# A change to a kernel

A Trainium2 kernel in raw Bass. Each change is traced through the code before it is run; then its result is given, and at the end why.

## The inputs

From the reference program:

~~~python
kernel_name = 'mk_cond_seq_d2_seqx_r4_622d43'
~~~

The reference program's inputs, by name, type and shape:

~~~text
x: float32 [8, 256, 512]
itok_B_17_1546: int32 [8]
itok_B_1_2: int32 [8]
_lenS: int32 [8]
L0_cond_Wq: float32 [512, 512]
L0_cond_Wk: float32 [512, 512]
L0_cond_Wv: float32 [512, 512]
L0_cond_Wp: float32 [512, 512]
L0_cond_bp: float32 [512]
L0_cond_cW1: float32 [512, 2048]
L0_cond_cb1: float32 [2048]
L0_cond_cW2: float32 [2048, 512]
L0_cond_cb2: float32 [512]
L0_cond_mW1: float32 [1024, 2048]
L0_cond_mb1: float32 [2048]
L0_cond_mW2: float32 [2048, 512]
L0_cond_mb2: float32 [512]
L1_cond_W_down: float32 [3, 512, 256]
L1_cond_b_down: float32 [3, 256]
L1_cond_W_up: float32 [3, 256, 512]
L1_cond_b_up: float32 [3, 512]
L1_cond_ln_w: float32 [3, 512]
L1_cond_ln_b: float32 [3, 512]
~~~

## The kernel

This version passes the check below. Parts that the changes do not touch are left out, as marked.

~~~python
from contextlib import ExitStack
import concourse.bass as bass
from concourse import mybir
F32 = mybir.dt.float32
F32R = mybir.dt.float32r
I32 = mybir.dt.int32
ACT = mybir.ActivationFunctionType
ALU = mybir.AluOpType
AX_X = mybir.AxisListType.X
P = 128
LN_EPS = 1e-5
KB = 1024
def build(nc, x, codes, experts, Wq, Wk, Wv, Wp, bp, cW1, cb1, cW2, cb2, mW1, mb1, mW2, mb2,
          W_down, b_down, W_up, b_up, ln_w, ln_b, out):
    B, T, V = x.shape
    H = cW1.shape[1]
    E, _, BN = W_down.shape
    SEQ = 2
    TB = SEQ * T
    NB = B // SEQ
    NBAT = NB // 2
# ... lines 22 to 26 left out
    NQ = H // (2 * P)
    QB = 3 * NQ
    RB = 2 * NQ
    EW = KT * BN
    x_rows = x.rearrange("b t v -> (b t) v")
    out_rows = out.rearrange("b t v -> (b t) v")
    cw1 = cW1.rearrange("(k p) n -> p k n", p=P)
    mw1 = mW1.rearrange("(k p) n -> p k n", p=P)
    cw2 = cW2.rearrange("(c p) n -> p c n", p=P)
    mw2 = mW2.rearrange("(c p) n -> p c n", p=P)
    square = [w.rearrange("(k p) n -> p k n", p=P) for w in (Wq, Wk, Wv, Wp)]
    down_v = W_down.rearrange("e (k p) n -> p (e k) n", p=P)
    up_v = W_up.rearrange("e (k p) n -> p (e k) n", p=P)
    bdown_v = b_down.rearrange("e (m p) -> (e m) p", p=P)
    row_of = lambda a: a.rearrange("(o b) -> o b", o=1)
    ln_v = (ln_w, ln_b)
    bup_v = b_up.rearrange("e (k p) -> (e k) p", p=P)
# ... lines 44 to 49 stand in the diff
    for _, n in BIAS:
        offs.append(at_row)
        at_row += n // P
    NROW = at_row
    BP, CB1, CB2, MB1, MB2 = offs
    with ExitStack() as ctx:
        sb = lambda name, shape, dt=F32: ctx.enter_context(nc.sbuf_tensor(name, shape, dt))
        sem = lambda name: ctx.enter_context(nc.semaphore(name))
        arena = sb("arena", [P, 220 * 256])
        base = nc.sbuf_base - 220 * KB
        at = lambda name, off, shape, dt=F32: nc.alloc_sbuf_tensor_at(name, shape, dt, offset=base + off)
        X0, Y0, W1H, W1R, W2R, SB0, ACC0, R0, S0 = (k * KB for k in (0, 56, 112, 144, 152, 160, 184, 200, 216))
# ... lines 62 to 81 left out
        veps = sb("veps", [P, TT])
        rstd = sb("rstd", [P, TT])
        mhalf = sb("mhalf", [P, TT])
        ssum = sb("ssum", [P, 2 * TT])
        nmean = sb("nmean", [P, 2 * TT])
        ssq = sb("ssq", [P, 2 * TT])
        warm = sb("warm", [P, 1])
        ta_hi = at("ta_hi", X0, [P, 7, 2, TB], F32R)
        ta_lo = at("ta_lo", X0 + 28 * KB, [P, 7, 2, TB], F32R)
        tc_hi = at("tc_hi", Y0, [P, 7, 2, TB], F32R)
        tc_lo = at("tc_lo", Y0 + 28 * KB, [P, 7, 2, TB], F32R)
        hid_hi = [at(f"hid_hi{i}", o, [P, 2, 2, 2, TB], F32R) for i, o in enumerate((Y0, X0))]
        hid_lo = [at(f"hid_lo{i}", o + 16 * KB, [P, 2, 2, 2, TB], F32R) for i, o in enumerate((Y0, X0))]
        w2_hi = [at(f"w2_hi{i}", o + 32 * KB, [P, 2, 2, V], F32R) for i, o in enumerate((Y0, X0))]
# ... lines 96 to 101 stand in the diff
        w2_raw = at("w2_raw", W2R, [P, 2, 2, V])
        sbc = at("sbc", SB0, [P, 3, 4, TB])
        acc = at("acc", ACC0, [P, KT, 2 * TB])
        xf = at("xf", R0, [P, 2, KT, TB])
        xs = at("xs", W1H + 16 * KB, [P, 2, KT, TB])
        x_hi = at("x_hi", X0, [P, 2, KT, TB], F32R)
        x_lo = at("x_lo", X0 + 16 * KB, [P, 2, KT, TB], F32R)
        y_hi = [at(f"y_hi{i}", o, [P, KT, TB], F32R) for i, o in enumerate((X0 + 32 * KB, Y0 + 32 * KB))]
        y_lo = [at(f"y_lo{i}", o, [P, KT, TB], F32R) for i, o in enumerate((X0 + 40 * KB, Y0 + 40 * KB))]
        probs = at("probs", X0 + 48 * KB, [P, 2, TT, T])
        aw_hi = [at(f"aw_hi{i}", Y0 + o * KB, [P, KT * V], F32R) for i, o in enumerate((0, 16))]
        aw_lo = [at(f"aw_lo{i}", Y0 + o * KB, [P, KT * V], F32R) for i, o in enumerate((8, 24))]
        pT_hi = [at(f"pT_hi{i}", o, [P, SEQ, TS * T], F32R) for i, o in enumerate((Y0 + 48 * KB, SB0))]
        pT_lo = [at(f"pT_lo{i}", o, [P, SEQ, TS * T], F32R) for i, o in enumerate((Y0 + 52 * KB, SB0 + 4 * KB))]
        vv_hi = [at(f"vv_hi{i}", o, [P, TT, V], F32R) for i, o in enumerate((W1H, SB0 + 8 * KB))]
        vv_lo = [at(f"vv_lo{i}", o, [P, TT, V], F32R) for i, o in enumerate((W1H + 8 * KB, SB0 + 16 * KB))]
        ao = at("ao", ACC0, [P, 2, KT, TB])
        x_raw = at("x_raw", W2R, [P, TT, V])
        sjunk = at("sjunk", X0 + 24 * KB, [P, 5, 2, V])
        t_f = at("t_f", W2R, [P, 2, 2, TB])
        wq_raw = at("wq_raw", W1R, [P, KT, V])
        wk_raw = at("wk_raw", Y0 + 32 * KB, [P, KT, V])
        wv_raw = at("wv_raw", ACC0, [P, KT, V])
        wp_raw = at("wp_raw", ACC0 + 8 * KB, [P, KT, V])
        wt_hi = [at(f"wt_hi{i}", X0 + 16 * i * KB, [P, KT, V], F32R) for i in range(3)]
        wt_lo = [at(f"wt_lo{i}", X0 + (16 * i + 8) * KB, [P, KT, V], F32R) for i in range(3)]
        wp_hi = at("wp_hi", SB0, [P, KT, V], F32R)
        wp_lo = at("wp_lo", SB0 + 8 * KB, [P, KT, V], F32R)
        bias_rows = at("bias_rows", SB0 + 16 * KB, [P, P])
        e_raw = [at(f"e_raw{k}", o, [P, 2, EW]) for k, o in enumerate((W1R, W2R, X0 + 48 * KB))]
        pair = lambda name, off, shape, size: (at(name + "h", off, shape, F32R), at(name + "l", off + size * KB, shape, F32R))
        e_at = {o: pair(f"e{k}", o, [P, SEQ, EW], 8) for k, o in enumerate((SB0, R0, Y0, Y0 + 16 * KB))}
        e_dn = [e_at[o] for o in (SB0, SB0, R0, SB0)]
        e_up = [e_at[o] for o in (R0, R0, Y0, Y0 + 16 * KB)]
        xp = [pair(f"xp{k}", o, [P, KT, TB], 8) for k, o in enumerate((W1H, Y0, Y0 + 32 * KB, W1H))]
        h3 = [pair(f"h3{k}", o, [P, MT, TB], 4) for k, o in enumerate((X0 + 48 * KB, X0 + 32 * KB, W1H + 16 * KB,
                                                                      SB0 + 16 * KB))]
        gel = [at(f"gel{k}", o, [P, MT, TB]) for k, o in enumerate((S0, X0 + 40 * KB, W1H + 24 * KB, S0))]
        ln_p = [at(f"ln_p{k}", o, [P, SEQ, 2, V]) for k, o in enumerate((W2R, Y0, Y0 + 48 * KB, X0))]
        def z_tile(pp, t):
            return acc[:, t, pp * TB:(pp + 1) * TB]
        ps = [ctx.enter_context(nc.psum_tensor(f"bank{i}", [P, 512], F32)) for i in range(8)]
# ... lines 144 to 150 stand in the diff
        w2_in = [sem(f"w2_in{s}") for s in range(2)]
        e_in = [[sem(f"e_in{t}_{s}") for s in range(2)] for t in range(3)]
        pre_in = [sem(f"pre_in{s}") for s in range(3)]
        pre_out = [sem(f"pre_out{s}") for s in range(3)]
        ln_in = [sem(f"ln_in{s}") for s in range(2)]
        stored = [sem(f"stored{s}") for s in range(2)]
        wtr_mm, fold_mm, bias_mm, v_mm, s_mm, pT_mm, down_mm, up_mm, l2_mm = (sem(n) for n in (
            "wtr_mm", "fold_mm", "bias_mm", "v_mm", "s_mm", "pT_mm", "down_mm", "up_mm",
            "l2_mm"))
        tr_mm, y_mm, pv_mm, x_h, ao_done = ([sem(f"{n}{k}") for k in range(KT)] for n in ("tr_mm", "y_mm", "pv_mm", "x_h", "ao_done"))
        z_done = [sem(f"z_done{p}") for p in range(2)]
        p1_mm, p2_mm, p3_mm, p4_mm, p5_mm, p6_mm, p7_mm = (sem(f"p{i}_mm") for i in range(1, 8))
        wtr_hi, wp_h, fold_hi, y_h, v_h, pT_h, exp_done, w1_h1, w1_h2, w2_h, e_h, xp_h, h3_h, t_hi = (
            sem(n) for n in ("wtr_hi", "wp_h", "fold_hi", "y_h", "v_h", "pT_h", "exp_done", "w1_h1",
                             "w1_h2", "w2_h", "e_h", "xp_h", "h3_h", "t_hi"))
        wtr_lo, wp_l, fold_lo, x_l, y_l, v_l, pT_l, w1_l1, w1_l2, w2_l, e_l, xp_l, h3_l, t_lo = (
            sem(n) for n in ("wtr_lo", "wp_l", "fold_lo", "x_l", "y_l", "v_l", "pT_l", "w1_l1", "w1_l2", "w2_l",
                             "e_l", "xp_l", "h3_l", "t_lo"))
        s1_done, s2_done, s5_done, c11_done, c12_done, c22_done, c21_done = (sem(n) for n in (
            "s1_done", "s2_done", "s5_done", "c11_done", "c12_done", "c22_done", "c21_done"))
        g_done = {k: sem(f"g{k}_done") for k in ("11", "12", "22", "21")}
        hid_h = {k: sem(f"hid_h{k}") for k in ("11", "12", "22", "21")}
        hid_l = {k: sem(f"hid_l{k}") for k in ("11", "12", "22", "21")}
        s_step, t_step, evac, resid_done, clip_done = (sem(n) for n in (
            "s_step", "t_step", "evac", "resid_done", "clip_done"))
        consts, iotas, ident_ready, bias_ready, ids_step, ids_ready, cb_step = (sem(n) for n in (
            "consts", "iotas", "ident_ready", "bias_ready", "ids_step", "ids_ready", "cb_step"))
        max_done, nmax_done, rinv_done, probs_done = (sem(n) for n in (
            "max_done", "nmax_done", "rinv_done", "probs_done"))
        sum_done, nmean_done, ssq_done = sem("sum_done"), sem("nmean_done"), sem("ssq_done")
        st_done, ag_done, ve_done, rstd_done, z_cent = (sem(n) for n in (
            "st_done", "ag_done", "ve_done", "rstd_done", "z_cent"))
# ... lines 183 to 188 stand in the diff
        T_NO = {n: k for k, n in enumerate(T_ORDER)}
        W_NO = {n: k for k, n in enumerate(("A11", "A12", "S1", "S2", "A22", "S3", "S4"))}
        BANKS = ((4, 5, 3), (0, 1, 2))
        TR_BANK, Y_BANK, S_BANK, V_BANK = (0, 0, 0, 4), (4, 4, 4, 0), (0, 0, 0, 4), (4, 4, 0, 4)
        E_STAGE = ((0, 0, 0, 0, 0, 0, 0, 0), (0, 0, 1, 1, 2, 2, 0, 0))
        E_LANDS = ((1, 1, 2, 2, 3, 3, 4, 4), (5, 5, 1, 1, 1, 1, 6, 6))
        E_RANK = ((0, 1, 2, 3, 4, 5, 6, 7), (0, 1, 4, 5, 2, 3, 6, 7))
        TILE = {"11": (0, 0, 0), "12": (0, 1, 1), "22": (1, 1, 2), "21": (1, 0, 3)}
        def mm3(dst, w_h, w_l, a_h, a_l, start, stop, **kw):
            nc.tensor.matmul(dst, w_l, a_h, start=start, stop=False, **kw)
            nc.tensor.matmul(dst, w_h, a_h, start=False, stop=False, **kw)
            return nc.tensor.matmul(dst, w_h, a_l, start=False, stop=stop, **kw)
        raws = ((wq_raw, wq_in), (wk_raw, wk_in), (wv_raw, wv_in))
        T_SEQ = ((0, 0), (1, 0), (0, 1), (1, 1), (0, 2), (1, 2), (0, 3), (1, 3), (2, 0), (2, 1), (2, 2), (2, 3))
        def load_weight_tile(queue, i, d):
            dst, landed = raws[i]
            cols = slice(d * P, (d + 1) * P)
            queue.dma_start(dst[:, :, cols], square[i][:, :, cols]).then_inc(landed[d], 16)
        def pe_prologue(pe):
# ... lines 208 to 210 left out
            def weight_tile(c):
# ... lines 212 to 216 left out
                for k in range(KT):
                    last = nc.tensor.transpose(ps[4 + c % 4][:, k * P:(k + 1) * P], src[:, k, d * P:(d + 1) * P],
                                               ident[:, :])
                last.then_inc(wtr_mm, 1)
            def fold_scores(d):
                pe.wait_ge(wtr_lo, 2 * d + 2)
                for m in range(KT):
                    last = mm3(ps[m][:, :], wt_hi[0][:, d, m * P:(m + 1) * P], wt_lo[0][:, d, m * P:(m + 1) * P],
                               wt_hi[1][:, d, :], wt_lo[1][:, d, :], d == 0, d == KT - 1)
                    if d == KT - 1:
                        last.then_inc(fold_mm, 1)
            def fold_values(m):
                for k in range(KT):
# ... lines 230 to 232 left out
                    last = mm3(ps[4 + m][:, :], wt_hi[2][:, k, m * P:(m + 1) * P], wt_lo[2][:, k, m * P:(m + 1) * P],
                               wp_hi[:, k, :], wp_lo[:, k, :], k == 0, k == KT - 1)
                last.then_inc(fold_mm, 1)
# ... lines 236 to 255 left out
        def pe_tr(pe, n, tiles=range(4)):
            pe.wait_ge(x_in, 16 * (n + 1))
            for k in (3, 0, 1, 2) if n == 2 else tiles:
# ... lines 259 to 267 left out
                for t in range(TT):
                    last = nc.tensor.transpose(ps[TR_BANK[n] + k][:, t * P:(t + 1) * P],
                                               x_raw[:, t, k * P:(k + 1) * P], ident[:, :])
                last.then_inc(tr_mm[k], 1)
        def pe_y(pe, n):
# ... lines 273 to 278 left out
            for k in range(KT):
# ... lines 280 to 282 left out
                for j in (2, 3, 0, 1) if n == 3 else range(KT):
# ... lines 284 to 291 left out
                    w = slice(k * V + j * P, k * V + (j + 1) * P)
                    last = mm3(ps[Y_BANK[n] + j][:, :], aw_hi[0][:, w], aw_lo[0][:, w], x_hi[:, i, k, :],
                               x_lo[:, i, k, :], k == 0, k == KT - 1)
                    if k == KT - 1:
                        last.then_inc(y_mm[j], 1)
        def pe_scores(pe, n):
            i = n % 2
            pe.wait_ge(y_l, 4 * n + 4)
            for t in range(TT):
# ... lines 301 to 305 left out
                elif n == 2:
                    pe.wait_ge(y_l, 12 + (2, 3, 0, 1).index(t) + 1)
# ... lines 308 to 311 left out
                seq = slice(t // TS * T, (t // TS + 1) * T)
                for k in range(KT):
                    last = mm3(ps[S_BANK[n] + t][:, 0:T], y_hi[i][:, k, t * P:(t + 1) * P],
                               y_lo[i][:, k, t * P:(t + 1) * P], x_hi[:, i, k, seq], x_lo[:, i, k, seq],
                               k == 0, k == KT - 1)
                last.then_inc(s_mm, 1)
        def pe_values(pe, n):
# ... lines 319 to 324 left out
            for t in range(TT):
# ... lines 326 to 334 left out
                for k in range(KT):
                    last = mm3(ps[V_BANK[n] + t][:, :], x_hi[:, i, k, t * P:(t + 1) * P],
                               x_lo[:, i, k, t * P:(t + 1) * P], aw_hi[1][:, k * V:(k + 1) * V],
                               aw_lo[1][:, k * V:(k + 1) * V], k == 0, k == KT - 1)
                last.then_inc(v_mm, 1)
        def pe_probs_T(pe, n):
            i = n % 2
            for b in range(SEQ):
# ... lines 343 to 347 left out
                for u in range(TS):
                    for s in range(TS):
                        last = nc.tensor.transpose(ps[2 * i + b][:, u * T + s * P:u * T + (s + 1) * P],
                                                   probs[:, i, b * TS + s, u * P:(u + 1) * P], ident[:, :])
                last.then_inc(pT_mm, 1)
        def pe_attend(pe, n):
            i = n % 2
            bank0 = 0 if i else 4
            for b in range(SEQ):
                pe.wait_ge(pT_l, 2 * n + b + 1)
                for e in range(KT):
# ... lines 359 to 362 left out
                    for u in range(TS):
                        w = b * TS + u
                        last = mm3(ps[bank0 + e][:, b * T:(b + 1) * T], vv_hi[i][:, w, e * P:(e + 1) * P],
                                   vv_lo[i][:, w, e * P:(e + 1) * P], pT_hi[i][:, b, u * T:(u + 1) * T],
                                   pT_lo[i][:, b, u * T:(u + 1) * T], u == 0, u == TS - 1)
                    if b == SEQ - 1:
                        last.then_inc(pv_mm[e], 1)
# ... lines 370 to 391 left out
        def pe_down(pe, n, parts=(0, 1)):
# ... lines 393 to 395 left out
            for m in parts:
# ... lines 397 to 404 left out
                for s in range(SEQ):
                    pe.wait_ge(e_l, 8 * bb + E_RANK[bb][4 * pp + s] + 1)
                    for k in range(KT):
                        if m == 0:
                            pe.wait_ge(xp_l, 4 * n + k + 1)
                        w = slice(k * BN + m * P, k * BN + (m + 1) * P)
                        last = mm3(ps[b0 + m][:, s * T:(s + 1) * T], d_hi[:, s, w], d_lo[:, s, w],
                                   p_hi[:, k, s * T:(s + 1) * T], p_lo[:, k, s * T:(s + 1) * T],
                                   k == 0, k == KT - 1)
                last.then_inc(down_mm, 1)
        def pe_up(pe, n):
# ... lines 416 to 436 left out
            for t in range(TT):
                s, tok = t // TS, slice(t * P, (t + 1) * P)
                pe.wait_ge(e_l, 8 * bb + E_RANK[bb][4 * pp + 2 + s] + 1)
                for m in range(MT):
                    w = slice(m * V, (m + 1) * V)
                    last = mm3(ps[b0 + t][:, :], t_hi3[:, m, tok], t_lo3[:, m, tok], u_hi[:, s, w],
                               u_lo[:, s, w], False, True, skip_group_check=True)
                last.then_inc(up_mm, 1)
        def pe_mlp(pe, b):
            def l1(i, bank, w, t, start):
                hi, lo = (tc_hi, tc_lo) if phase_of(i) == 2 else (ta_hi, ta_lo)
                which = phase_of(i) // 2
                if i in (0, 1, 2 * NQ, 2 * NQ + 1):
                    pe.wait_ge(t_lo, 14 * b + 7 * which + T_NO[t] + 1)
                for k in range(2):
                    last = mm3(ps[BANKS[i % 2][bank]][:, :], w1_hi[i % 2][:, W_NO[w], k, :],
                               w1_lo[i % 2][:, W_NO[w], k, :], hi[:, T_NO[t], k, :], lo[:, T_NO[t], k, :],
# ... lines 454 to 462 stand in the diff
                        pe.wait_ge(ao_done[0], 2 * b + 1 + i)
                    l1(i, 0, "A11", "B11", True).then_inc(p1_mm, 1)
                elif which == 2:
                    if i >= 2:
                        pe.wait_ge(c11_done, g - 1)
                    else:
# ... lines 469 to 475 stand in the diff
                        pe.wait_ge(ao_done[3 - i], 2 * b + 2)
                    l1(i, 2, "S1", "T1", True).then_inc(p5_mm, 1)
                else:
                    pe.wait_ge(s1_done, g + 1)
                    l1(i, 0, "S2", "T2", False).then_inc(p6_mm, 1)
# ... lines 481 to 487 stand in the diff
                    pe.wait_ge(c22_done, g + 1)
# ... lines 489 to 495 stand in the diff
                r = l2_of(b, i)
                reg, slot = phase_of(i) // 2, r % 2
                t, j = divmod(k, KT)
                if k == 0:
                    pe.wait_ge(w2_l, r + 1)
                    pe.wait_ge(hid_l["11"], r + 1)
                    pe.wait_ge(hid_l["21"], r + 1)
                elif k == KT:
                    pe.wait_ge(hid_l["12"], r + 1)
                    pe.wait_ge(hid_l["22"], r + 1)
                if 8 * (r - RB * b) + k >= 2:
# ... lines 507 to 509 left out
                for c in range(2):
                    w = slice(j * P, (j + 1) * P)
                    last = mm3(ps[6 + k % 2][:, :], w2_hi[reg][:, slot, c, w], w2_lo[reg][:, slot, c, w],
                               hid_hi[reg][:, slot, c, t, :], hid_lo[reg][:, slot, c, t, :], c == 0, c == 1)
                last.then_inc(l2_mm, 1)
# ... lines 515 to 517 left out
            for it in range(2, QB + 2):
                new, old, dn = it < QB, 2 <= it - 1 < QB, has_l2(it - 2)
                for step, which in enumerate((1, 2, 7, 5, 6, 4, 3)):
# ... lines 521 to 531 left out
        def pe_program(pe):
            pe_prologue(pe)
            for b in range(NBAT):
                pe_attention(pe, b)
                pe_mlp(pe, b)
            pe_down(pe, 2 * NBAT - 2)
            pe_down(pe, 2 * NBAT - 1)
            pe_up(pe, 2 * NBAT - 2)
            pe_up(pe, 2 * NBAT - 1)
        def act_copy(dst, src):
            return nc.scalar.activation(dst, src, ACT.Copy)
        def raw_blocks(i):
# ... lines 544 to 554 stand in the diff
                    for e in range(KT):
                        act.wait_ge(pv_mm[e], 2 * b + 1)
                elif b:
                    act.wait_ge(p3_mm, QB * b)
                    act.wait_ge(xd_out, 32 * b)
# ... lines 560 to 573 stand in the diff
            act.wait_ge(w2_in[r % 2], 16 * (r // 2) + 16)
            if r % RB >= 2:
                act.wait_ge(l2_mm, 8 * (r - 1))
            if i >= NQ:
                act.wait_ge(p3_mm, quad(b, 2 * NQ))
            act_copy(w2_hi[phase_of(i) // 2][:, r % 2, :, :], w2_raw[:, r % 2, :, :]).then_inc(w2_h, 1)
        def act_slot_free(act, b, i, key):
            j = i - 3
            if j < 0:
                return
            if phase_of(j) == 1:
                act.wait_ge(pre_out[j % 3], 16 * pre_count(b, j))
            else:
                act.wait_ge(hid_l[key], l2_of(b, j) + 1)
        def act_s(act, b, i, which):
            g = quad(b, i)
            landed, bank, tile, key, done = {1: (p1_mm, 0, 0, "11", s1_done), 2: (p6_mm, 0, 1, "12", s2_done),
# ... lines 591 to 605 left out
        def act_c21_copy(act, b, i):
            act_slot_free(act, b, i, "21")
            act.wait_ge(p4_mm, quad(b, i) + 1)
            act_copy(sbc[:, i % 3, 3, :], ps[BANKS[i % 2][0]][:, :]).then_inc(c21_done, 1)
        def act_gelu(act, b, i, key):
            g, r = quad(b, i), l2_of(b, i)
# ... lines 612 to 615 left out
            if key == "21" and phase_of(i) == 0:
                act_slot_free(act, b, i, key)
                act.wait_ge(p4_mm, g + 1)
                last = nc.scalar.activation(dst, ps[BANKS[i % 2][0]][:, :], ACT.Gelu, **kw)
                last.then_inc(c21_done, 1)
                act.wait_ge(c21_done, g + 1)
                return
            act.wait_ge({"11": c11_done, "12": c12_done, "22": c22_done, "21": c21_done}[key], g + 1)
            nc.scalar.activation(dst, dst, ACT.Gelu, **kw).then_inc(g_done[key], 1)
        def act_hid(act, b, i, key):
            r = l2_of(b, i)
            c, t, tile = TILE[key]
            reg = phase_of(i) // 2
            if key != "21" or reg:
                act.wait_ge(g_done[key], gelu_count(b, i, key))
            if r % NQ >= 2:
                act.wait_ge(l2_mm, 8 * (r - 2) + 4 + 4 * t)
            elif reg:
                act.wait_ge(p3_mm, quad(b, 2 * NQ))
# ... lines 635 to 641 stand in the diff
            1 for q in range(NQ, i + 1) if q % 3 == i % 3)
        def t_source(which, name):
            if which == 0:
                return ao[:, int(name[2]) - 1, 2 * (int(name[1]) - 1):2 * int(name[1]), :]
            tok = int(name[2]) - 1
            return acc[:, 2 * (int(name[1]) - 1):2 * int(name[1]), tok * TB:(tok + 1) * TB]
        T_SLOT = {"T1": 0, "T2": 1, "T3": 0, "T4": 1}
        T_STEP = {"T1": 1, "T2": 2, "T3": 3, "T4": 4}
        def t_value(which, name):
            return t_source(which, name) if name[0] == "B" else t_f[:, T_SLOT[name], :, :]
        def act_t(act, b, which, name):
            hi = tc_hi if which else ta_hi
            if name[0] == "T":
                act.wait_ge(t_step, 8 * b + 4 * which + T_STEP[name])
            elif which:
                act.wait_ge(evac, 8 * (RB * b + NQ))
# ... lines 658 to 670 left out
        def act_x_copy(act, n):
            for c, k in enumerate((3, 0, 1, 2) if n == 2 else range(KT)):
# ... lines 673 to 701 left out
        def act_expert_piece(act, bb, k):
            pp, part, s = k // 4, k // 2 % 2, k % 2
            n = 2 * bb + pp
            act.wait_ge(e_in[E_STAGE[bb][k]][s], 16 * E_LANDS[bb][k])
            if n == 0:
                if part:
# ... lines 708 to 711 left out
            elif n == 1:
                if part:
# ... lines 714 to 716 left out
            elif n == 2:
                if part:
                    act.wait_ge(p3_mm, QB * NBAT)
                else:
                    act.wait_ge(resid_done, 2 * NBAT)
            elif part:
                act.wait_ge(p3_mm, QB * NBAT)
# ... lines 724 to 726 left out
            dst = (e_up if part else e_dn)[n][0]
            act_copy(dst[:, s, :], e_raw[E_STAGE[bb][k]][:, s, :]).then_inc(e_h, 1)
        def act_xp(act, n):
            bb, pp = divmod(n, 2)
            for j in range(KT):
                act.wait_ge(clip_done, 4 * n + j + 1)
                if j == 0:
# ... lines 734 to 736 left out
                    else:
                        act.wait_ge(p3_mm, QB * (bb + 1))
                act_copy(xp[n][0][:, j, :], acc[:, j, pp * TB:(pp + 1) * TB]).then_inc(xp_h, 1)
        def act_up_bias(act, n):
            bb, pp = divmod(n, 2)
            for j in range(KT):
                act.wait_ge(xp_l, 4 * n + j + 1)
                for s in range(SEQ):
                    c0 = (2 * n + s) * KT + j
                    part = acc[:, j, pp * TB + s * T:pp * TB + (s + 1) * T]
                    last = nc.scalar.activation(part, part, ACT.Identity, bias=bu_all[:, c0:c0 + 1])
                last.then_inc(xb_done, 1)
        def act_down(act, n, parts=(0, 1)):
            bb, pp = divmod(n, 2)
            bank0 = (0, 4, 0, 2)[n]
            for m in parts:
                act.wait_ge(down_mm, 2 * n + m + 1)
                if m == 0:
                    if n == 0:
                        act.wait_ge(w1_l2, 2 * QB)
                    elif n == 1:
                        act.wait_ge(s_mm, 12)
                    elif n == 2:
                        act.wait_ge(p3_mm, QB * NBAT)
# ... lines 761 to 763 left out
                for s in range(SEQ):
                    c0 = (2 * n + s) * MT + m
                    cols = slice(s * T, (s + 1) * T)
                    bank = ps[bank0 + m]
                    nc.scalar.activation(h3[n][0][:, m, cols], bank[:, cols], ACT.Gelu, bias=bd_all[:, c0:c0 + 1])
                    last = nc.scalar.activation(gel[n][:, m, cols], bank[:, cols], ACT.Gelu,
                                                bias=bd_all[:, c0:c0 + 1])
                last.then_inc(h3_h, 1)
        def act_mlp(act, b, tail):
            cms_t = {10: ("B11", "B21"), 11: ("T1", "B22"), 12: ("T2",), 13: ("T3",), 14: ("T4",)}
            for it in range(QB + 2):
# ... lines 775 to 779 left out
                flat, border = NQ + 2 <= it < 2 * NQ + 2, it == 2 * NQ + 1
# ... lines 781 to 792 left out
                if it in (2, 2 * NQ + 2):
# ... lines 794 to 798 left out
                if 0 < it < QB - 1 and not flat and it not in (2, 2 * NQ + 2):
# ... lines 800 to 836 left out
        def act_prologue(act):
            act.dma_start(exp_i[:, :], row_of(experts)).then_inc(experts_in, 16)
            for c, (i, d) in enumerate(T_SEQ):
# ... lines 840 to 847 left out
            for slot, bank0, tiles in ((0, 0, range(KT)), (1, 4, range(KT - 1))):
                act_tiles(act, fold_mm, slot * KT, bank0,
                          lambda k: aw_hi[slot][:, k * V:(k + 1) * V], fold_hi, tiles)
        def act_attention(act, b):
# ... lines 852 to 854 left out
            if b == 0:
                act_x_hi(act, n)
                act_tiles(act, fold_mm, KT, 4, lambda k: aw_hi[1][:, k * V:(k + 1) * V], fold_hi, (KT - 1,))
# ... lines 858 to 930 left out
        A_NO = {pt: c for c, pt in enumerate(A_STAT)}
        def act_stats(act):
            for c, (pp, t) in enumerate(A_STAT):
                col = slice(TT * pp + t, TT * pp + t + 1)
# ... lines 935 to 943 left out
            act_prologue(act)
            for b in range(NBAT):
                act_attention(act, b)
                act_mlp(act, b, b + 1 < NBAT)
            act_expert_last(act)
        sub = lambda dst, a, hi: nc.vector.tensor_tensor(dst, a, hi.bitcast(F32), ALU.subtract)
        def dve_y(dve, n):
            for c, j in enumerate((2, 3, 0, 1) if n == 3 else range(KT)):
                dve.wait_ge(y_h, 4 * n + c + 1)
                sub(y_lo[n % 2][:, j, :], ps[Y_BANK[n] + j][:, :], y_hi[n % 2][:, j, :]).then_inc(y_l, 1)
        def dve_tiles(dve, hi_sem, n0, bank0, hi, lo, lo_sem, tiles=range(4)):
            for k in tiles:
# ... lines 956 to 968 stand in the diff
            nc.vector.tensor_tensor(sf[:, 1, :, :], sf[:, 0, :, :], a11, ALU.subtract).then_inc(s_step, 1)
# ... lines 970 to 976 stand in the diff
                if p < 2:
                    sub(w1_lo[i % 2][:, p, :, :], (a11, a12)[p], w1_hi[i % 2][:, p, :, :]).then_inc(w1_l1, 1)
                else:
# ... lines 980 to 986 stand in the diff
            sub(w1_lo[i % 2][:, 5:7, :, :], (s_g if i == 1 else s_f)[:, 2:4, :, :], w1_hi[i % 2][:, 5:7, :, :]).then_inc(w1_l2, 1)
        def dve_w2(dve, b, i):
            r = l2_of(b, i)
            reg = phase_of(i) // 2
            dve.wait_ge(w2_h, r + 1)
            sub(w2_lo[reg][:, r % 2, :, :], w2_raw[:, r % 2, :, :], w2_hi[reg][:, r % 2, :, :]).then_inc(w2_l, 1)
        def dve_s_pre(dve, b, i, which):
            g = quad(b, i)
            landed, bank, tile, done = {1: (p1_mm, 0, 0, s1_done), 2: (p6_mm, 0, 1, s2_done),
                                        5: (p5_mm, 2, 2, s5_done)}[which]
            if i < 2 * NQ + 3:
                dve.wait_ge({1: c11_done, 2: c12_done, 5: c22_done}[which], g - 2)
# ... lines 999 to 1003 left out
        in_count = lambda b, i: sum(1 for q in range(2 * NQ + 3, QB) if q % 3 == i % 3) * b + sum(
            1 for q in range(2 * NQ + 3, i + 1) if q % 3 == i % 3)
        def dve_c21_pre(dve, b, i):
            dve.wait_ge(p4_mm, quad(b, i) + 1)
            if i < 2 * NQ + 3:
                dve.wait_ge(c21_done, quad(b, i) - 2)
            dst = sbc[:, i % 3, 3, :]
            nc.vector.tensor_tensor(dst, ps[BANKS[i % 2][0]][:, :], dst, ALU.add).then_inc(c21_done, 1)
        def dve_c(dve, b, i, key):
            g = quad(b, i)
            first, landed, bank, tile, done = {"11": (s1_done, p2_mm, 1, 0, c11_done),
                                               "22": (s5_done, p7_mm, 0, 2, c22_done),
                                               "12": (s2_done, p3_mm, 2, 1, c12_done)}[key]
# ... lines 1017 to 1027 left out
        def dve_evac(dve, b, i, k):
# ... lines 1029 to 1036 left out
            if r % RB == NQ and k == 0:
# ... lines 1038 to 1043 left out
        def dve_t_sum(dve, b, which, name):
# ... lines 1045 to 1047 left out
            if name == "T1":
                if which:
                    dve.wait_ge(evac, 8 * (RB * b + NQ))
                    dve.wait_ge(w2_l, RB * b + NQ)
# ... lines 1052 to 1072 left out
        def dve_resid(dve, b, t):
            if t == 0:
                dve.wait_ge(t_hi, 14 * b + 14)
                dve.wait_ge(t_lo, 14 * b + 14)
                if b:
                    dve.wait_ge(xr_in, 32 * b)
# ... lines 1079 to 1117 left out
        def dve_expert_piece(dve, bb, k):
            pp, part, s = k // 4, k // 2 % 2, k % 2
            hi, lo = (e_up if part else e_dn)[2 * bb + pp]
# ... lines 1121 to 1160 left out
        R_NO = {pt: 4 * NBAT - 3 + c + 1 for c, pt in enumerate(R_TILE)}
        def dve_eps_last(dve, pp, t):
            one = slice(t, t + 1)
            if (pp, t) in A_NO:
                col = slice(TT * pp + t, TT * pp + t + 1)
# ... lines 1166 to 1206 left out
        def dve_prologue(dve):
# ... lines 1208 to 1216 left out
            for c, (i, d) in enumerate(T_SEQ):
# ... lines 1218 to 1222 left out
            cols = lambda k: slice(k * V, (k + 1) * V)
            for slot, bank0, tiles in ((0, 0, range(KT)), (1, 4, (0, 1))):
                dve_tiles(dve, fold_hi, slot * KT, bank0, lambda k: aw_hi[slot][:, cols(k)],
                          lambda k: aw_lo[slot][:, cols(k)], fold_lo, tiles)
# ... lines 1227 to 1230 left out
            dve_tiles(dve, fold_hi, KT, 4, lambda k: aw_hi[1][:, cols(k)], lambda k: aw_lo[1][:, cols(k)], fold_lo, (2,))
# ... lines 1232 to 1243 left out
        def dve_attention(dve, b):
# ... lines 1245 to 1247 left out
            if b == 0:
                dve_x_lo(dve, n)
                dve_tiles(dve, fold_hi, KT, 4, lambda k: aw_hi[1][:, k * V:(k + 1) * V],
                          lambda k: aw_lo[1][:, k * V:(k + 1) * V], fold_lo, (KT - 1,))
# ... lines 1252 to 1307 left out
        def dve_mlp_flat(dve, b, it):
            third = it >= 2 * NQ
            if it == 2 * NQ + 1:
# ... lines 1311 to 1326 left out
            if it == NQ + 2:
                dve_evac(dve, b, NQ - 1, 7)
# ... lines 1329 to 1374 left out
        def dve_mlp(dve, b):
            for it in range(QB + 2):
# ... lines 1377 to 1379 left out
                if NQ + 2 <= it < 2 * NQ + 2:
# ... lines 1381 to 1389 left out
                first_down = it == 2 * NQ + 2
# ... lines 1391 to 1481 left out
        def pool_program(pool):
            nc.gpsimd.memset(ident[:, :], 0.0).then_inc(iotas, 1)
            nc.gpsimd.iota(feat_i[:, :], pattern=[[P, KT]], base=0, channel_multiplier=1).then_inc(iotas, 1)
            pool.wait_ge(iotas, 2)
            nc.gpsimd.affine_select(out=ident[:, :], in_=ident[:, :], compare_op=ALU.not_equal, fill=1.0, base=0,
                                    pattern=[[-1, P]], channel_multiplier=1).then_inc(ident_ready, 1)
            pool.wait_ge(consts, 1)
            halves = [slice(2 * h, 2 * h + 2) for h in range(2)]
            singles = [slice(t, t + 1) for t in range(TT)]
            for n in range(NB):
                last = (halves[0], singles[2], singles[3]) if n == NB - 2 else tuple(singles[t] for t in (0, 1, 3, 2))
                for c, part in enumerate(halves if n < NB - 2 else last):
                    pool.wait_ge(ve_done, (2 * n if n < NB - 1 else 2 * NB - 1) + c + 1)
# ... lines 1495 to 1502 stand in the diff
        def load_w2(sp, b, i):
            r = l2_of(b, i)
            src = mw2 if phase_of(i) else cw2
            c = 2 * chunk_of(i)
            sp.dma_start(w2_raw[:, r % 2, :, :], src[:, c:c + 2, :]).then_inc(w2_in[r % 2], 16)
        def load_x(sp, n):
            sp.dma_start(x_raw[:, :, :], x_rows[n * TB:(n + 1) * TB, :].rearrange("(t p) v -> p t v", p=P))\
                .then_inc(x_in, 16)
        def load_piece(sp, bb, k):
            pp, part, s = k // 4, k // 2 % 2, k % 2
            stage = E_STAGE[bb][k]
            e = expert_id(sp, 4 * bb + 2 * pp + s)
            if part:
# ... lines 1516 to 1519 left out
                             down_v[:, bass.ds(e * KT, KT), :]).then_inc(e_in[stage][s], 16)
        def load_norm(sp, n):
            bb, pp = divmod(n, 2)
            for s in range(SEQ):
                e = expert_id(sp, 4 * bb + 2 * pp + s)
                for i, src in enumerate(ln_v):
                    sp.dma_start(ln_p[n][:, s, i, :], src[bass.ds(e, 1), :].to_broadcast([P, V])).then_inc(ln_in[pp], 16)
        def store_pair(sp, n):
            bb, pp = divmod(n, 2)
            for t in range(TT):
                sp.wait_ge(z_done[pp], 4 * bb + t + 1)
# ... lines 1531 to 1539 stand in the diff
                        sp.wait_ge(t_lo, 14 * b + 7 * (it // NQ // 2) + 6 + it % 2)
                    if r >= 2:
                        sp.wait_ge(w2_l, r - 1)
                    load_w2(sp, b, it)
                if it == QB - 2 and b + 1 == NBAT:
                    load_piece(sp, b, 4)
                    load_piece(sp, b, 5)
                if it == QB and b + 1 == NBAT:
                    sp.wait_ge(w1_l2, 2 * QB * NBAT)
                    load_piece(sp, b, 0)
                    load_piece(sp, b, 1)
                if b and it == 4:
                    sp.wait_ge(up_mm, 8 * b)
                    sp.wait_ge(xd_out, 32 * b)
                    for t in range(2):
                        sp.dma_start(xf[:, t, :, :].rearrange("p k n -> p (k n)"), xt_d[t, :, :]).then_inc(xr_in, 16)
                j = it - 1
                if NQ <= j < 2 * NQ - 3:
                    g = quad(b, j)
                    sp.wait_ge(c12_done, g + 1)
                    sp.wait_ge(c21_done, g + 1)
                    sp.dma_start(pre_d[j - NQ, :, :], sbc[:, j % 3, :, :].rearrange("p c n -> p (c n)"))\
                        .then_inc(pre_out[j % 3], 16)
                j = it + 1
                if 2 * NQ + 3 <= j < QB:
                    for key in ("11", "12", "22", "21"):
                        sp.wait_ge(hid_l[key], l2_of(b, j - 3) + 1)
                    src = NQ + chunk_of(j)
# ... lines 1568 to 1570 left out
        def sync_program(sp):
# ... lines 1572 to 1574 left out
            sp.wait_ge(ids_ready, 1)
            for b in range(B):
                e = expert_id(sp, b)
                sp.dma_start(bias_rows[BD + b * MT:BD + (b + 1) * MT, :], bdown_v[bass.ds(e * MT, MT), :]).then_inc(bd_in, 16)
                sp.dma_start(bias_rows[BU + b * KT:BU + (b + 1) * KT, :], bup_v[bass.ds(e * KT, KT), :]).then_inc(bu_in, 16)
            load_x(sp, 0)
            sp.dma_start(codes_i[:, :], row_of(codes).to_broadcast([P, B])).then_inc(codes_in, 16)
            sp.wait_ge(wtr_mm, 2 * KT)
            load_w1(sp, 0, 0)
            load_w1(sp, 0, 1)
            for k in range(KT):
                sp.wait_ge(tr_mm[k], 1)
# ... lines 1587 to 1594 stand in the diff
                load_x(sp, 2 * b)
                sp.wait_ge(w1_l2, 2 * QB * b)
# ... lines 1597 to 1603 stand in the diff
                    sp.dma_start(aw_hi[0][:, cols].bitcast(F32), proj_hi[:, 0, cols]).then_inc(aw_in[2 * h], 16)
                    sp.dma_start(aw_lo[0][:, cols].bitcast(F32), proj_lo[:, 0, cols]).then_inc(aw_in[2 * h], 16)
                for k in range(KT):
                    sp.wait_ge(tr_mm[k], 2 * b + 1)
                load_x(sp, 2 * b + 1)
                sp.dma_start(aw_hi[1][:, :].bitcast(F32), proj_hi[:, 1, :]).then_inc(aw_in[1], 16)
                sp.dma_start(aw_lo[1][:, :].bitcast(F32), proj_lo[:, 1, :]).then_inc(aw_in[1], 16)
                sp.wait_ge(xf_done, 8 * b + 4)
                sp.dma_start(xt_d[0, :, :], xs[:, 0, :, :].rearrange("p k n -> p (k n)")).then_inc(xd_out, 16)
                for k in (2, 3):
                    sp.wait_ge(e_l, 8 * (b - 1) + k - 1)
                    load_piece(sp, b - 1, k)
# ... lines 1616 to 1619 left out
                sp.dma_start(xt_d[1, :, :], xs[:, 1, :, :].rearrange("p k n -> p (k n)")).then_inc(xd_out, 16)
# ... lines 1621 to 1636 left out
            sp.wait_ge(p3_mm, QB * NBAT)
# ... lines 1638 to 1667 left out
def kernel(**inputs):
# ... lines 1669 to 1673 left out
    for name in _INS:
        a = np.ascontiguousarray(inputs[name])
        arrays[f"in_{name}"] = a
        args.append(nc.dram_tensor(f"in_{name}", a.shape, mybir.dt.from_np(a.dtype), kind="ExternalInput").ap())
    shape = inputs['x'].shape
    args.append(nc.dram_tensor("out_0", shape, F32, kind="ExternalOutput").ap())
# ... lines 1680 to 1682 left out
~~~

## The check

Each version is built for the chip and then run in the instruction-level simulator with its race detector on. The run must end, and the outputs must be finite and agree with the reference within bounds. A version can fail by a data race, a semaphore race, a deadlock, NaN or inf, wrong values, a read of memory that it has not written, or a refusal by the build. The simulator fills memory that was never written with NaN and refuses most reads of bytes that still belong to an earlier tile. The race detector takes semaphore waits and drains, with what follows from them, as order. Queue order serves between TensorE's matmuls and transposes, except in the row-tile case below; on another engine it does not order a compute instruction's write after an earlier compute instruction's read, whatever the distance. It also counts as data races, when nothing orders them, two engines on one PSUM bank and 32-partition quadrant, reads included; two matmuls from different row tiles of one tiling mode into one bank and quadrant; and two Pool instructions in which different Q7 cores both read or both write the same 16 partitions, the cores being counted from each operand's start partition. A wait on an engine's compute instruction covers its earlier compute instructions. Most reads of SBUF or PSUM bytes last written under another tensor's name are refused, padding included.

## Change 1, to the kernel above

~~~diff
--- before.py
+++ after.py
@@ -44,6 +44,8 @@
     proj_hi = nc.dram_tensor("proj_hi", (P, 2, KT * V), F32, kind="Internal").ap()
     proj_lo = nc.dram_tensor("proj_lo", (P, 2, KT * V), F32, kind="Internal").ap()
     pre_d = nc.dram_tensor("pre_d", (NQ - 3, P, 4 * TB), F32, kind="Internal").ap()
+    KEPT = tuple(range(2, NQ)) + tuple(range(2 * NQ, QB))
+    w1_d = nc.dram_tensor("w1_d", (len(KEPT), P, 2, 7 * 2 * P), F32, kind="Internal").ap()
     xt_d = nc.dram_tensor("xt_d", (2, P, KT * TB), F32, kind="Internal").ap()
     BIAS = ((bp, V), (cb1, H), (cb2, V), (mb1, H), (mb2, V))
     offs, at_row = [], 0
@@ -96,6 +98,7 @@
         w2_lo = [at(f"w2_lo{i}", o + 40 * KB, [P, 2, 2, V], F32R) for i, o in enumerate((Y0, X0))]
         w1_hi = [at(f"w1_hi{i}", W1H + o * KB, [P, 7, 2, P], F32R) for i, o in enumerate((18, 0))]
         w1_lo = [at(f"w1_lo{i}", W1H + (o + 7) * KB, [P, 7, 2, P], F32R) for i, o in enumerate((18, 0))]
+        w1_both = [at(f"w1_both{i}", W1H + o * KB, [P, 2, 7 * 2 * P]) for i, o in enumerate((18, 0))]
         s_f = at("s_f", S0, [P, 4, 2, P])
         s_g = at("s_g", X0 + 52 * KB, [P, 4, 2, P])
         w1_raw = at("w1_raw", W1R, [P, 2, KT, 2 * P])
@@ -144,7 +147,7 @@
         wq_in, wk_in, wv_in = ([sem(f"w{w}_in{t}") for t in range(KT)] for w in "qkv")
         wp_in, bias_in, codes_in, experts_in, bd_in = (sem(n) for n in (
             "wp_in", "bias_in", "codes_in", "experts_in", "bd_in"))
-        proj_out, x_in, xd_out, xr_in = sem("proj_out"), sem("x_in"), sem("xd_out"), sem("xr_in")
+        split_out, x_in, xd_out, xr_in = sem("split_out"), sem("x_in"), sem("xd_out"), sem("xr_in")
         aw_in = [sem(f"aw_in{s}") for s in range(3)]
         bu_in, xf_done, xb_done = sem("bu_in"), sem("xf_done"), sem("xb_done")
         w1_in = [sem(f"w1_in{s}") for s in range(2)]
@@ -183,6 +186,11 @@
         phase_of = lambda i: i // NQ
         chunk_of = lambda i: (i + NQ - 3) % NQ if i >= 2 * NQ else i % NQ
         quad = lambda b, i: QB * b + i
+        is_kept = lambda b, i: b > 0 and i in KEPT
+        split_no = lambda b, i: quad(b, i) - (sum(1 for j in KEPT if j < i) if b else 0)
+        kept_same = lambda b, i: sum(1 for j in KEPT if j < i and j % 2 == i % 2) if b else 0
+        w1_landed = lambda b, i, part=1: 16 * (QB // 2 * b + i // 2 + kept_same(b, i) + part)
+        w1_stored = lambda i: 64 + 16 * sum(1 for j in KEPT if j <= i)
         has_l2 = lambda i: 0 <= i < QB and phase_of(i) != 1
         l2_of = lambda b, i: RB * b + (i if i < NQ else i - NQ)
         T_ORDER = ("B11", "B21", "T1", "B22", "T2", "T3", "T4")
@@ -454,9 +462,12 @@
                                start and k == 0, k == 1, skip_group_check=True)
                 return last
             def first(i, which):
-                g = quad(b, i)
+                g, n = quad(b, i), split_no(b, i)
                 if which == 1:
-                    pe.wait_ge(w1_l1, 3 * g + 2)
+                    if is_kept(b, i):
+                        pe.wait_ge(w1_in[i % 2], w1_landed(b, i, 1))
+                    else:
+                        pe.wait_ge(w1_l1, 3 * n + 2)
                     if i >= 2:
                         pe.wait_ge(c21_done, g - 1)
                     else:
@@ -469,7 +480,8 @@
                         pe.wait_ge(ao_done[1], 2 * b + 1 + i)
                     l1(i, 1, "A12", "B21", True).then_inc(p2_mm, 1)
                 elif which == 5:
-                    pe.wait_ge(w1_l1, 3 * g + 3)
+                    if not is_kept(b, i):
+                        pe.wait_ge(w1_l1, 3 * n + 3)
                     if i >= 2:
                         pe.wait_ge(c12_done, g - 1)
                     else:
@@ -481,7 +493,10 @@
             def second(i, which):
                 g = quad(b, i)
                 if which == 7:
-                    pe.wait_ge(w1_l2, 2 * g + 2)
+                    if is_kept(b, i):
+                        pe.wait_ge(w1_in[i % 2], w1_landed(b, i, 2))
+                    else:
+                        pe.wait_ge(w1_l2, 2 * split_no(b, i) + 2)
                     pe.wait_ge(s2_done, g + 1)
                     l1(i, 0, "S3", "T3", False).then_inc(p7_mm, 1)
                 elif which == 4:
@@ -489,7 +504,7 @@
                     l1(i, 0, "A22", "T4", False).then_inc(p4_mm, 1)
                 else:
                     if i < 2:
-                        pe.wait_ge(w1_l2, 2 * g + 2)
+                        pe.wait_ge(w1_l2, 2 * split_no(b, i) + 2)
                     pe.wait_ge(s5_done, g + 1)
                     l1(i, 2, "S4", "B22", False).then_inc(p3_mm, 1)
             def l2(i, k):
@@ -544,11 +559,15 @@
             raw = w1_raw[:, i % 2, :, :]
             return raw[:, 0:2, 0:P], raw[:, 2:4, 0:P], raw[:, 0:2, P:2 * P], raw[:, 2:4, P:2 * P]
         def act_w1_first(act, b, i, part):
-            g = quad(b, i)
+            if is_kept(b, i):
+                return
+            g, n = quad(b, i), split_no(b, i)
             sf = s_g if i == 1 else s_f
             a11, a12, _, _ = raw_blocks(i)
             if part == 0:
-                act.wait_ge(w1_in[i % 2], 16 * (g // 2) + 16)
+                act.wait_ge(w1_in[i % 2], w1_landed(b, i))
+                if b == 0 and i - 2 in KEPT:
+                    act.wait_ge(split_out, w1_stored(i - 2))
                 if i >= 2:
                     act.wait_ge(p6_mm, g - 1)
                 elif i:
@@ -560,14 +579,16 @@
                 act_copy(w1_hi[i % 2][:, 0, :, :], a11).then_inc(w1_h1, 1)
                 act_copy(w1_hi[i % 2][:, 1, :, :], a12).then_inc(w1_h1, 1)
             else:
-                act.wait_ge(s_step, 4 * g + 3)
+                act.wait_ge(s_step, 4 * n + 3)
                 act_copy(w1_hi[i % 2][:, 2:4, :, :], sf[:, 0:2, :, :]).then_inc(w1_h1, 1)
         def act_w1_second(act, b, i):
-            g = quad(b, i)
+            if is_kept(b, i):
+                return
+            g, n = quad(b, i), split_no(b, i)
             if i >= 2:
                 act.wait_ge(p3_mm, g - 1)
             act_copy(w1_hi[i % 2][:, 4, :, :], raw_blocks(i)[3]).then_inc(w1_h2, 1)
-            act.wait_ge(s_step, 4 * g + 4)
+            act.wait_ge(s_step, 4 * n + 4)
             act_copy(w1_hi[i % 2][:, 5:7, :, :], (s_g if i == 1 else s_f)[:, 2:4, :, :]).then_inc(w1_h2, 1)
         def act_w2(act, b, i):
             r = l2_of(b, i)
@@ -635,7 +656,7 @@
             elif b:
                 act.wait_ge(z_done[1], 4 * b)
             else:
-                act.wait_ge(proj_out, 64)
+                act.wait_ge(split_out, 64)
             act_copy(hid_hi[reg][:, r % 2, c, t, :], sbc[:, i % 3, tile, :]).then_inc(hid_h[key], 1)
         gelu_count = lambda b, i, key: l2_of(b, i) + 1 if key != "21" else NQ * b + (i - 2 * NQ) + 1
         pre_count = lambda b, i: sum(1 for q in range(NQ, 2 * NQ - 3) if q % 3 == i % 3) * b + sum(
@@ -956,13 +977,15 @@
                 dve.wait_ge(hi_sem, n0 + k + 1)
                 sub(lo(k), ps[bank0 + k][:, :], hi(k)).then_inc(lo_sem, 1)
         def dve_s(dve, b, i):
-            g = quad(b, i)
+            if is_kept(b, i):
+                return
+            g = split_no(b, i)
             a11, a12, a21, a22 = raw_blocks(i)
             sf = s_g if i == 1 else s_f
             if g and i != 1:
                 dve.wait_ge(w1_l1, 3 * g)
                 dve.wait_ge(w1_l2, 2 * g)
-            dve.wait_ge(w1_in[i % 2], 16 * (g // 2) + 16)
+            dve.wait_ge(w1_in[i % 2], w1_landed(b, i))
             nc.vector.tensor_tensor(sf[:, 0, :, :], a21, a22, ALU.add).then_inc(s_step, 1)
             nc.vector.tensor_tensor(sf[:, 2, :, :], a11, a21, ALU.subtract).then_inc(s_step, 1)
             dve.wait_ge(s_step, 4 * g + 1)
@@ -970,7 +993,9 @@
             dve.wait_ge(s_step, 4 * g + 3)
             nc.vector.tensor_tensor(sf[:, 3, :, :], a12, sf[:, 1, :, :], ALU.subtract).then_inc(s_step, 1)
         def dve_w1_first(dve, b, i, parts=(0, 1, 2)):
-            g = quad(b, i)
+            if is_kept(b, i):
+                return
+            g = split_no(b, i)
             a11, a12, _, _ = raw_blocks(i)
             for p in parts:
                 dve.wait_ge(w1_h1, 3 * g + p + 1)
@@ -980,7 +1005,9 @@
                     sub(w1_lo[i % 2][:, 2:4, :, :], (s_g if i == 1 else s_f)[:, 0:2, :, :],
                         w1_hi[i % 2][:, 2:4, :, :]).then_inc(w1_l1, 1)
         def dve_w1_second(dve, b, i):
-            g = quad(b, i)
+            if is_kept(b, i):
+                return
+            g = split_no(b, i)
             dve.wait_ge(w1_h2, 2 * g + 1)
             sub(w1_lo[i % 2][:, 4, :, :], raw_blocks(i)[3], w1_hi[i % 2][:, 4, :, :]).then_inc(w1_l2, 1)
             dve.wait_ge(w1_h2, 2 * g + 2)
@@ -1495,8 +1522,18 @@
                     nc.gpsimd.tensor_tensor(rstd[:, part], veps[:, part], mhalf[:, part], ALU.pow).then_inc(rstd_done, 1)
         def expert_id(sp, seq):
             return sp.value_load(exp_id[0:1, seq:seq + 1], min_val=0, max_val=E - 1)
+        def kept_part(t, part):
+            blocks = slice(0, 4 * 2 * P) if part == 1 else slice(4 * 2 * P, 7 * 2 * P)
+            return t[:, :, blocks]
+        def load_kept(sp, b, i, part):
+            sp.wait_ge(w1_in[i % 2], w1_landed(b, i, part) - 16)
+            if i >= 2:
+                sp.wait_ge(p6_mm if part == 1 else p3_mm, quad(b, i - 2) + 1)
+            sp.dma_start(kept_part(w1_both[i % 2], part), kept_part(w1_d[KEPT.index(i), :, :, :], part))\
+                .then_inc(w1_in[i % 2], 16)
+        def store_kept(sp, i):
+            sp.dma_start(w1_d[KEPT.index(i), :, :, :], w1_both[i % 2][:, :, :]).then_inc(split_out, 16)
         def load_w1(sp, b, i):
-            g = quad(b, i)
             src = (cw1[:, 0:KT, :], mw1[:, 0:KT, :], mw1[:, KT:2 * KT, :])[phase_of(i)]
             c = chunk_of(i) * 2 * P
             sp.dma_start(w1_raw[:, i % 2, :, :], src[:, :, c:c + 2 * P]).then_inc(w1_in[i % 2], 16)
@@ -1531,9 +1568,19 @@
                 sp.dma_start(out_rows[n * TB + t * P:n * TB + (t + 1) * P, :], z_tile(pp, t)).then_inc(stored[pp], 16)
         def sync_mlp(sp, b):
             for it in range(QB + 2):
-                if it + 2 < QB:
-                    sp.wait_ge(w1_l2, 2 * quad(b, it) + 2)
+                if it + 2 < QB and not is_kept(b, it + 2):
+                    last = max(j for j in range(it + 1) if j % 2 == it % 2 and not is_kept(b, j))
+                    sp.wait_ge(w1_l2, 2 * split_no(b, last) + 2)
+                    if is_kept(b, it):
+                        sp.wait_ge(w1_in[it % 2], w1_landed(b, it, 2))
                     load_w1(sp, b, it + 2)
+                if b == 0 and it in KEPT:
+                    sp.wait_ge(w1_l2, 2 * it + 2)
+                    store_kept(sp, it)
+                if it + 2 < QB and is_kept(b, it + 2):
+                    load_kept(sp, b, it + 2, 1)
+                if 1 <= it < QB - 1 and is_kept(b, it + 1):
+                    load_kept(sp, b, it + 1, 2)
                 if has_l2(it):
                     r = l2_of(b, it)
                     if it in (0, 1, 2 * NQ, 2 * NQ + 1):
@@ -1587,8 +1634,8 @@
             load_x(sp, 1)
             sp.wait_ge(fold_lo, 2 * KT)
             for slot in range(2):
-                sp.dma_start(proj_hi[:, slot, :], aw_hi[slot][:, :].bitcast(F32)).then_inc(proj_out, 16)
-                sp.dma_start(proj_lo[:, slot, :], aw_lo[slot][:, :].bitcast(F32)).then_inc(proj_out, 16)
+                sp.dma_start(proj_hi[:, slot, :], aw_hi[slot][:, :].bitcast(F32)).then_inc(split_out, 16)
+                sp.dma_start(proj_lo[:, slot, :], aw_lo[slot][:, :].bitcast(F32)).then_inc(split_out, 16)
             sync_mlp(sp, 0)
             for b in range(1, NBAT):
                 sp.wait_ge(w2_l, RB * b)
@@ -1597,7 +1644,7 @@
                 load_piece(sp, b - 1, 0)
                 load_piece(sp, b - 1, 1)
                 sp.wait_ge(p3_mm, QB * b)
-                sp.wait_ge(proj_out, 64)
+                sp.wait_ge(split_out, 64)
                 half = KT * V // 2
                 for h in range(2):
                     cols = slice(h * half, (h + 1) * half)
~~~

### Trace

**Step 1. The hunks in order.**
- DRAM: adds `KEPT` and `w1_d` `(len(KEPT), P, 2, 1792)`.
- SBUF: adds `w1_both0` and `w1_both1`, F32 `[P, 2, 1792]`, at `W1H + 18 KB` and `W1H + 0`.
- Semaphores: `proj_out` is renamed `split_out`.
- Helpers: `is_kept`, `split_no`, `kept_same`, `w1_landed`, `w1_stored`.
- PE `first` and `second`: for kept chunks the waits move from `w1_l1`/`w1_l2` to `w1_in`; other chunks count by `split_no`.
- ACT `act_w1_first`/`act_w1_second`: return early for kept chunks; a new `split_out` wait for b = 0; `s_step` is counted by `split_no`.
- ACT `act_hid`: waits on `split_out` 64.
- DVE `dve_s`, `dve_w1_first`, `dve_w1_second`: early returns, with new counts.
- SP: adds `kept_part`, `load_kept` and `store_kept`; `load_w1` drops an unused `g`.
- SP `sync_mlp`: new conditions for the load, the store and the kept loads.
- Projection stores and the later wait use `split_out`.

**Step 2. Sizes.** `cms_t` has key 10 for "B11", and the flat range starts at `NQ + 2`. That suggests NQ = 8 and QB = 24. `E_STAGE` has two rows and `h3` has four entries, which suggests NBAT = 2. KEPT is then 2..7 and 16..23, 14 chunks. These sizes are inferred.

**Step 3. Does the combined layout match?** `w1_hi[1]` is `[P, 7, 2, P]` of four bytes, 7168 bytes per partition at `W1H`, and `w1_lo[1]` begins at `W1H + 7 KB`. `w1_both1` covers 14336 bytes from `W1H`, with index 0 of its dim 1 on hi and index 1 on lo. The other slot is the same at +18 KB, ending at +32 KB. No SBUF is added. `kept_part` part 1 takes columns 0:1024, blocks 0..3, and part 2 takes blocks 4..6. For kept chunks the PE order agrees: A11, A12, S1, S2 first, then S3, A22, S4. The addresses are right.

**Step 4. Do the `w1_in` counts hold?** For b = 0, `w1_landed(0, i)` is `16 * (i // 2 + 1)`, the old value.
- b = 1, i = 0: 16 × 13.
- b = 1, i = 2: part 1 gives 16 × 14, part 2 gives 16 × 15.
- b = 1, i = 4: 12 + 2 + 1 + 1 = 16 units for part 1.
- b = 1, i = 8: 12 + 4 + 3 + 1 = 20 units. The loads before it are 12 + 1 + 6 = 19, so it is the 20th.

`load_kept` waits for `w1_landed(b, i, part) - 16` before it issues, which keeps kept loads of one parity apart. These numbers hold.

**Step 5. Split counts.** `split_no(1, 0)` is 24, `split_no(1, 8)` is 32 − 6 = 26, and `split_no(1, 15)` is 33. DVE performs splits 0..23 in b = 0 and ten more in b = 1. `w1_l2` therefore ends at 2 × 34 = 68.

**Step 6. Who wrote the bytes that `store_kept` reads?** The sequence in b = 0 at it = 2 is `sp.wait_ge(w1_l2, 2 * it + 2)`, that is 6, then `store_kept(sp, 2)`. The store reads `w1_both[i % 2][:, :, :]`, slot 0.

For b = 0 `is_kept` is false, so chunk 2 is produced by `act_copy(w1_hi[i % 2][:, 0, :, :], a11)` with its sister copies, and by `sub(w1_lo[i % 2][...])`. Those writes carry the names `w1_hi0` and `w1_lo0`. Does anything write `w1_both0` before this read? The only writer of `w1_both` is `load_kept`, called only when `b > 0`. `w1_both0` is a separate tensor made by `nc.alloc_sbuf_tensor_at`, not a bitcast or slice of `w1_hi0`.

The semaphore wait orders the accesses but does not change the owner of the bytes. The check refuses most reads of bytes last written under another tensor's name. All 14336 bytes per partition of this source are in that position, so the first store meets the refusal.

The reverse crossing exists too: in b = 1 `load_kept` writes `w1_both`, and PE reads `w1_hi[i % 2]` and `w1_lo[i % 2]`. By contrast, the projection reload writes `aw_hi[0][:, cols].bitcast(F32)`, which keeps its tensor's name.

**Step 7. Does the program reach that store?** SP needs `w1_l2` at 2, 4 and 6 for it = 0, 1, 2. Chunk 2's load is issued at it = 0. The new ACT wait `if b == 0 and i - 2 in KEPT` first applies at i = 4, so chunks 0 to 3 do not depend on a store. At it = 2 SP issues the load of chunk 4 into `w1_raw` and then the store. No printed line blocks before it; the bodies of `act_mlp` and `dve_mlp` are partly left out.

**Step 8. Is the store ordered against its producers?** `w1_l2` at 6 is DVE's last split of chunk 2. DVE waited for `w1_h2`, and its earlier instructions are covered by the same wait. No data race arises here.

**Step 9. Can different increments meet the `split_out` waits?** For chunk 4 ACT waits for `w1_stored(2)` = 80, meaning 64 for the projections and 16 for store 2. Store 3 is issued once `w1_l2` reaches 8, with no wait for store 2's completion and with no dependence on ACT having passed 80. The Trainium skill's DMA page says that two in-flight DMAs on one semaphore can fill each other's count, because their engines finish independently. Partial increments of stores 2 and 3 can meet 80. This is a real semaphore race, but it needs store 2 to have been issued, and so to have made the read of step 6.

**Step 10. Were all users of the old `w1_l2` count moved?** In `sync_mlp`, at `it == QB and b + 1 == NBAT`, the line `sp.wait_ge(w1_l2, 2 * QB * NBAT)` is untouched. With NBAT = 2 it asks for 96, and step 5 ends at 68. SP would stop for ever before `load_piece(sp, b, 0)`. The wait `2 * QB * b` with b = 1 asks for 48, which b = 0 supplies, so that one closes. The hang is certain but lies at the end of the last batch, long after it = 2 of the first.

**Step 11. Operand legality.** The kept load and store are SBUF/DRAM copies with F32 on both sides, issued from SP, with no cast and a partition dim of 128. Nothing for the build to refuse appears.

**Step 12. Weighing.** Three faults stand. The refused read of `w1_both0` is met first, in batch 0 at it = 2, on every schedule. The semaphore race on `split_out` follows as the stores proceed. The wait for 96 would hang only in the last batch. The forecast is a refused read of bytes that belong to `w1_hi0`/`w1_lo0`; if that refusal did not fire, the semaphore race and then the hang would still prevent a pass.

Verdict before the run: it reads memory that it has not written, or goes out of bounds (chance of passing: 2 in 100).

### Result

The version read memory that it had not written, or went out of bounds.

~~~text
RuntimeError: Attempt to read data for sbuf tensor w1_both0_65 (id: 49) accessed memory that's potentially conflicting with
  - w1_hi0_61 (line 62, 
~~~

## Why change 1 failed

Another version passed the same check. Against the failing version (the hunks that bear on the fault; one other is left out):

~~~diff
--- before.py
+++ after.py
@@ -96,9 +96,9 @@
         hid_lo = [at(f"hid_lo{i}", o + 16 * KB, [P, 2, 2, 2, TB], F32R) for i, o in enumerate((Y0, X0))]
         w2_hi = [at(f"w2_hi{i}", o + 32 * KB, [P, 2, 2, V], F32R) for i, o in enumerate((Y0, X0))]
         w2_lo = [at(f"w2_lo{i}", o + 40 * KB, [P, 2, 2, V], F32R) for i, o in enumerate((Y0, X0))]
-        w1_hi = [at(f"w1_hi{i}", W1H + o * KB, [P, 7, 2, P], F32R) for i, o in enumerate((18, 0))]
-        w1_lo = [at(f"w1_lo{i}", W1H + (o + 7) * KB, [P, 7, 2, P], F32R) for i, o in enumerate((18, 0))]
-        w1_both = [at(f"w1_both{i}", W1H + o * KB, [P, 2, 7 * 2 * P]) for i, o in enumerate((18, 0))]
+        w1_both = [at(f"w1_both{i}", W1H + o * KB, [P, 2, 7, 2, P], F32R) for i, o in enumerate((18, 0))]
+        w1_hi = [t[:, 0, :, :, :] for t in w1_both]
+        w1_lo = [t[:, 1, :, :, :] for t in w1_both]
         s_f = at("s_f", S0, [P, 4, 2, P])
         s_g = at("s_g", X0 + 52 * KB, [P, 4, 2, P])
         w1_raw = at("w1_raw", W1R, [P, 2, KT, 2 * P])
@@ -1523,16 +1523,20 @@
         def expert_id(sp, seq):
             return sp.value_load(exp_id[0:1, seq:seq + 1], min_val=0, max_val=E - 1)
         def kept_part(t, part):
-            blocks = slice(0, 4 * 2 * P) if part == 1 else slice(4 * 2 * P, 7 * 2 * P)
-            return t[:, :, blocks]
+            return (t[:, :, 0:4, :, :] if part == 1 else t[:, :, 4:7, :, :]).rearrange("p h w k n -> p h (w k n)")
         def load_kept(sp, b, i, part):
             sp.wait_ge(w1_in[i % 2], w1_landed(b, i, part) - 16)
             if i >= 2:
                 sp.wait_ge(p6_mm if part == 1 else p3_mm, quad(b, i - 2) + 1)
-            sp.dma_start(kept_part(w1_both[i % 2], part), kept_part(w1_d[KEPT.index(i), :, :, :], part))\
+                if part == 2 and i < 4:
+                    sp.wait_ge(p4_mm, quad(b, i - 2) + 1)
+            sp.dma_start(kept_part(w1_both[i % 2][:, :, :, :, :], part).bitcast(F32),
+                         kept_part(w1_d[KEPT.index(i), :, :, :, :, :], part))\
                 .then_inc(w1_in[i % 2], 16)
         def store_kept(sp, i):
-            sp.dma_start(w1_d[KEPT.index(i), :, :, :], w1_both[i % 2][:, :, :]).then_inc(split_out, 16)
+            sp.wait_ge(split_out, w1_stored(i) - 16)
+            sp.dma_start(w1_d[KEPT.index(i), :, :, :, :, :].rearrange("p h w k n -> p (h w k n)"),
+                         w1_both[i % 2][:, :, :, :, :].rearrange("p h w k n -> p (h w k n)").bitcast(F32)).then_inc(split_out, 16)
         def load_w1(sp, b, i):
             src = (cw1[:, 0:KT, :], mw1[:, 0:KT, :], mw1[:, KT:2 * KT, :])[phase_of(i)]
             c = chunk_of(i) * 2 * P
@@ -1592,7 +1596,7 @@
                     load_piece(sp, b, 4)
                     load_piece(sp, b, 5)
                 if it == QB and b + 1 == NBAT:
-                    sp.wait_ge(w1_l2, 2 * QB * NBAT)
+                    sp.wait_ge(w1_l2, 2 * split_no(NBAT - 1, QB))
                     load_piece(sp, b, 0)
                     load_piece(sp, b, 1)
                 if b and it == 4:
~~~

In batch 0 at `it = 2`, SP waits for `w1_l2` ≥ 6 and calls `store_kept(sp, 2)`, which reads `w1_both[0]`. Those bytes were written by `act_copy(w1_hi[i % 2]...)` and `sub(w1_lo[i % 2]...)`, and `w1_hi0`, `w1_lo0` and `w1_both0` were separate tensors made by `alloc_sbuf_tensor_at` over one range. The only writer under `w1_both` is `load_kept`, which runs for `b > 0`. The check's rule decides: most reads of bytes last written under another tensor's name are refused, this store's among them. The message names `w1_both0` as reader and `w1_hi0` as the conflicting tensor.

The repair allocates one F32R `w1_both` and makes `w1_hi` and `w1_lo` slices of it; the DMAs use rearranged, bitcast views. Writer and reader now share a tensor. For this fault that gives the checker true ownership, and the layout stays the same: hi 7168 bytes per partition, lo directly behind.

By the code, this read alone would not harm a chip: addresses match, and `w1_l2` ≥ 6 orders the last split before the store. The same version would still hang later, however. `2 * QB * NBAT` asks `w1_l2` for 96 (sizes inferred as QB 24, NBAT 2), while skipped splits leave it at 68 (not run).

On a chip. Only the checker objects to this; by the code and the pages no harm to the result on a chip follows (not run).

The trace in hindsight. Step 6 decided it, with the right store, slot and tensor names. The result settles the doubt in step 7 about unprinted bodies: the store was reached. Step 9's shared `split_out` race is closed in the passing version by `sp.wait_ge(split_out, w1_stored(i) - 16)`, and step 10's 96 against 68 by `2 * split_no(NBAT - 1, QB)`; neither showed in this run. The sizes in step 2 were inferred, as it says. Steps 4 and 8 did not test `load_kept` part 2 against PE's reads of A22; the repair adds a `p4_mm` wait for `i < 4`, so a race there is likely. The printed PE order `(1, 2, 7, 5, 6, 4, 3)` puts A22 before the `p3_mm` step for later chunks, but the order for the first two chunks is left out.

To carry over. When a change adds a second tensor over existing SBUF bytes so that one DMA can move them, check that the writers use that same tensor or views of it. When iterations start to skip a counted step, also recompute every wait on that count, even in lines the change leaves alone.
